# A change to a kernel

A Trainium2 kernel in raw Bass. Each change is traced through the code before it is run; then its result is given, and at the end why.

## The inputs

From the reference program:

~~~python
kernel_name = 'mk_audio_tower_d1_tok_audfeat1024_r4_1b0c00'
~~~

The reference program's inputs, by name, type and shape:

~~~text
x: float32 [16, 375, 256]
L0_tok_W: float32 [256, 768]
L0_tok_b: float32 [256]
L0_attn_Wi: float32 [768, 256]
L0_attn_conv_w: float32 [384, 1, 4]
L0_attn_conv_b: float32 [384]
L0_attn_Wg: float32 [768, 384]
L0_attn_bg: float32 [768]
L0_attn_forget_base: float32 [384]
L0_attn_Wo: float32 [256, 384]
L0_ffn_w1: float32 [1024, 256]
L0_ffn_b1: float32 [1024]
L0_ffn_w2: float32 [256, 1024]
L0_ffn_b2: float32 [256]
~~~

## The kernel

This version passes the check below. Parts that the changes do not touch are left out, as marked.

~~~python
from contextlib import ExitStack
import concourse.bass as bass
from concourse import mybir
ALU = mybir.AluOpType
ACT = mybir.ActivationFunctionType
F32 = mybir.dt.float32
F32R = mybir.dt.float32r
P = 128
NSEQ = 16
T_IN = 375
DIM = 256
SHIFTS = (0, 3, 6)
T = T_IN - SHIFTS[-1]
NH = 3
TP = T + 1
TT = 123
NT = T // TT
KX = DIM // P
HID = 384
KH = HID // P
FF = 1024
KF = FF // P
PART = ((0, 6), (6, 8))
LAST_PART = ((0, 2), (2, 4), (4, 6), (6, 8))
TAPS = 4
NJ = len(SHIFTS) * KX
NQ, NR = 41, 3
X_AT = (0, NR * (NQ + 1), 2 * NR * (NQ + 1))
DIRECT = 3
Y_TERMS = (4, 3, 1, 0, 2)
LN_EPS = 1e-5
BETA_EPS = 1e-6
GATE_C = -8.0
S_CONVW, S_CONVB, S_BG, S_BASE, S_B1 = 0, 12, 15, 21, 24
S_COLS = 32
WARM_UP, KEEP_WARM = 19, 12
SP_STEPS, SP_TERMS, SP_SPLIT = 20, 9, 2
BANK_FG = (7, 0, 1, 5, 6, 4)
BANK_FG_FIRST = (5, 6, 7, 4, 2, 3)
BANK_FG_SECOND = (5, 6, 7, 0, 1, 4)
BANK_T2 = (2, 3)
BANK_TOK = (7, 0, 1)
BANK_TOK_SECOND = (2, 3, 4)
BANK_E_FIRST = (5, 6, 4, 2, 3, 1, 5, 6)
BANK_E = (2, 3, 1, 5, 6, 4, 2, 3)
BANK_T1 = (7, 0)
BANK_T1_FIRST = (5, 6)
BANK_T1_SECOND = (0, 1)
BANK_ALPHA = (2, 3)
BANK_E_NEXT_LAST = (7, 0, 1, 2, 3, 5, 6, 4)
BANK_ATT_LAST = (7, 0, 1)
BANK_T2_LAST = (7, 0)
BANK_E_LAST = (6, 4, 1, 2, 3, 5, 6, 4)
BANK_FFN_LAST = {-2: (2, 3, 5), -1: (7, 0, 1)}
BANK_U = (7, 0, 1)
BANK_GATE = (2, 3, 4)
GATE_ORDER = (2, 0, 1)
BANK_ATT = (5, 6, 4)
BANK_FFN = 2
def need(eng, sem, value):
    if isinstance(value, int) and value <= 0:
        return
    eng.wait_ge(sem, value)
def parts(n):
    return LAST_PART if at(n, NSEQ - 2) or at(n, NSEQ - 1) else PART
def fg_banks(n):
    return BANK_FG_FIRST if at(n, 0) else BANK_FG_SECOND if at(n, 1) else BANK_FG
def tok_banks(n):
    return BANK_TOK_SECOND if at(n, 1) else BANK_TOK
def e_banks(n):
    return BANK_E_FIRST if at(n, 0) else BANK_E_NEXT_LAST if at(n, NSEQ - 2) else BANK_E_LAST if at(n, NSEQ - 1) else BANK_E
def at(i, k):
    return isinstance(i, int) and i == k
def tower(nc, xT, wtokT, wiT, wgT, woT, w1T, w2T, params, rows, out):
    with ExitStack() as ctx:
        def sb(name, shape, dt=F32):
            return ctx.enter_context(nc.sbuf_tensor(name, shape, dt))
        def sem(name):
            return ctx.enter_context(nc.semaphore(name))
        ps = ctx.enter_context(nc.psum_tensor("ps", [P, 8, 512], F32))
        gw_h, gw_l = sb("gw_h", [P, 5, KX, DIM], F32R), sb("gw_l", [P, 5, KX, DIM], F32R)
# ... lines 82 to 84 left out
        w1_sign = sb("w1_sign", [P, KX, FF], F32R)
# ... lines 86 to 107 left out
        xn = sb("xn", [P, NT, DIM])
# ... lines 109 to 114 left out
        xb_h, xb_l = sb("xb_h", [P, KX, TP], F32R), sb("xb_l", [P, KX, TP], F32R)
        uc = sb("uc", [P, 2, KH, T])
        stage_i = uc[:, :, :, :].rearrange("p s a b -> p (s a b)")[:, 0:KX * 2 * HID]
        u_h, u_l = sb("u_h", [P, KH, TP], F32R), sb("u_l", [P, KH, TP], F32R)
# ... lines 119 to 129 left out
        g_h, g_l = sb("g_h", [P, KF, T], F32R), sb("g_l", [P, KF, T], F32R)
        flat_gh, flat_gl = (a[:, :, :].rearrange("p a b -> p (a b)") for a in (g_h, g_l))
        tok_wh, tok_wl = (a[:, 0:NJ * DIM].rearrange("p (j o) -> p j o", j=NJ) for a in (flat_gh, flat_gl))
        x1_h, x1_l = (a[:, NJ * DIM:NJ * DIM + KX * T_IN].rearrange("p (a b) -> p a b", a=KX)
                      for a in (flat_gh, flat_gl))
        y0_h, y0_l = (a[:, NJ * DIM:NJ * DIM + KH * T] for a in (flat_gh, flat_gl))
        flat_uh, flat_ul = (a[:, :, :].rearrange("p a b -> p (a b)")[:, 0:KH * T] for a in (u_h, u_l))
        tok_raw = stage_a[:, 0:NJ * DIM].rearrange("p (j o) -> p j o", j=NJ)
        in_x = [sem("in_x0"), sem("in_x1")]
        in_tok = [sem("in_tok0"), sem("in_tok1")]
        in_wi, in_wg, in_wo = sem("in_wi"), sem("in_wg"), sem("in_wo")
        in_w1, in_w2, in_par, in_row = sem("in_w1"), sem("in_w2"), sem("in_par"), sem("in_row")
        out_stored = [sem("out_stored0"), sem("out_stored1")]
        consts_ready, ident_zero, ident_ready, pads_ready = (
            sem("consts_ready"), sem("ident_zero"), sem("ident_ready"), sem("pads_ready"))
# ... lines 145 to 153 left out
        tok_done, h_ready = sem("tok_done"), sem("h_ready")
# ... lines 155 to 159 left out
        tap0_ready, taps, u_hi, u_lo = sem("tap0_ready"), sem("taps"), sem("u_hi"), sem("u_lo")
        gate_ready = sem("gate_ready")
        fg_done, tanh_ready = sem("fg_done"), sem("tanh_ready")
        decay_ready, sq_ready, ln_ready, beta_ready = (
            sem("decay_ready"), sem("sq_ready"), sem("ln_ready"), sem("beta_ready"))
        v_ready, xt_ready, scanned, y_ready, y_hi, y_lo = (
            sem("v_ready"), sem("xt_ready"), sem("scanned"), sem("y_ready"), sem("y_hi"), sem("y_lo"))
        att_done, h2_ready = sem("att_done"), sem("h2_ready")
        xn2_ready, t2_done, xb_hi, xb_lo = sem("xn2_ready"), sem("t2_done"), sem("xb_hi"), sem("xb_lo")
        ff1_done, g_ready, g_hi, g_lo = sem("ff1_done"), sem("g_ready"), sem("g_hi"), sem("g_lo")
        ffn_done, ffn_scaled, outb_ready, out_ready = (
            sem("ffn_done"), sem("ffn_scaled"), sem("outb_ready"), sem("out_ready"))
        def raw(a):
            return a.bitcast(F32)
        def steps(body):
            for i in range(NSEQ):
                body(i, i % 2)
        def ffn_tile(n, t):
            if at(n, NSEQ - 2) or at(n, NSEQ - 1):
                return ps[0:TT, BANK_FFN_LAST[n - NSEQ][t], 0:DIM]
            return ps[0:TT, BANK_FFN:BANK_FFN + 2].rearrange("p b n -> p (b n)")[:, t * DIM:(t + 1) * DIM]
        def tok_before(n):
            return 3 * n if n <= DIRECT else 3 * DIRECT + 5 * (n - DIRECT)
        def delayed(a, k, d):
            at0 = X_AT[d % NR] + NR * (d // NR)
            return a[:, k, at0:at0 + TT]
        def delays(a, d):
            at0 = X_AT[d % NR] + NR * (d // NR)
            return a[:, :, at0:at0 + TT]
        def by_time(a):
            return a.rearrange("p (q s r) -> p q s r", s=NT, r=NR)
        def by_tile(a):
            return a.rearrange("p (s q r) -> p q s r", s=NT, r=NR)
        def y_before(n):
            return n if n <= 2 else 2 * n - 2
        def y_groups(n):
            return ((0, KH),) if n < 2 else ((0, 2), (2, KH))
        def gated_parts(n):
            return (y0_h, y0_l) if at(n, 0) else (flat_uh, flat_ul)
        def y_tile(y, k, t):
            return y[:, (t * KH + k) * TT:(t * KH + k + 1) * TT]
        def state_by_tile(a, b):
            flat = state[:, :, :].rearrange("p a b -> p (a b)")
            return flat.rearrange("p (m s r) -> p s m r", s=NT, r=NR)[:, :, a * NQ:b * NQ]
        def y_by_tile(y, a, b):
            return y.rearrange("p (s m r) -> p s m r", s=NT, r=NR)[:, :, a * NQ:b * NQ]
        def state_chunk_by_tile(c):
            return state[:, c].rearrange("p (q s r) -> p s q r", s=NT, r=NR)
        def y_chunk_by_tile(y, c):
            return y.rearrange("p (s c q r) -> p c s q r", s=NT, c=KH, r=NR)[:, c]
# ... lines 210 to 213 left out
        def exists(i):
            return not isinstance(i, int) or 0 <= i < NSEQ
# ... lines 216 to 218 left out
            def load(n, p):
                need(sp_eng, x_split, n - 1)
                sp_eng.dma_start(x_raw[:, p], xT[n]).then_inc(in_x[p], 16)
            def store(n, p):
                need(sp_eng, out_ready, n + 1)
                sp_eng.dma_start(out[n], outb[0:TT, p]).then_inc(out_stored[p], 16)
# ... lines 225 to 243 left out
            def body(i, p):
                if exists(i + 3):
                    load(i + 3, 1 - p)
                if exists(i - 1):
                    store(i - 1, 1 - p)
# ... lines 249 to 253 left out
        def _(pool):
# ... lines 255 to 264 left out
            def split_x(n, p):
                pool.wait_ge(x_hi, n + 1)
                hi, lo = (x1_h, x1_l) if at(n, 1) else (x_h[:, :, :], x_l[:, :, :])
                pool.tensor_tensor(lo, x_raw[:, p], raw(hi), ALU.subtract).then_inc(x_split, 1)
            def x_differences(n, p):
                pool.wait_ge(in_x[p], 8 * (n - p) + 16)
                pool.wait_ge(x_split, n)
                if n > DIRECT:
                    pool.wait_ge(h2_ready, 3 * (n - 3) + 1)
                x = x_raw[:, p]
                pool.tensor_tensor(v[:, 1], delays(x, 3), delays(x, 1), ALU.subtract).then_inc(x_diff, 1)
                pool.tensor_tensor(v[:, 2], delays(x, 4), delays(x, 2), ALU.subtract).then_inc(x_diff, 1)
                pool.tensor_tensor(v[:, 0], delays(x, 2), delays(x, 0), ALU.subtract).then_inc(x_diff, 1)
# ... lines 278 to 291 left out
            def rsqrt(n, which, tiles=slice(0, NT)):
                pool.wait_ge(veps_ready[which], norm_step(n, which, tiles))
                pool.tensor_tensor(rstd[which][0:TT, tiles], var_eps[which][0:TT, tiles], mhalf[0:TT, tiles],
                                   ALU.pow).then_inc(rstd_ready[which], 1)
            def residual(n, p):
                if at(n, 0):
                    pool.wait_ge(h2_ready, NT)
                else:
                    rsqrt(n, 1)
                    pool.wait_ge(xn2_ready, 3 * n + NT)
                    if n + 3 < NSEQ:
                        x_differences_late(n + 3, 1 - p)
                if at(n, 1):
                    pool.wait_ge(gw_lo, 3)
                if not at(n, 0) and not at(n, 1):
                    pool.wait_ge(out_stored[p], 8 * (n - p))
                for t in range(NT):
                    ins = pool.tensor_tensor(outb[0:TT, p, t], h[0:TT, n % NH, t], row[0:TT, 1], ALU.add)
                ins.then_inc(outb_ready, 1)
                if at(n, 0):
                    rsqrt(0, 1)
            def body(i, p):
                if at(i, 1):
                    residual(0, 0)
                    tok_sums()
                if at(i, 1):
                    rsqrt(2, 0, slice(0, 2))
                    rsqrt(2, 0, slice(2, NT))
                elif exists(i + 1) and not at(i, 0):
                    rsqrt(i + 1, 0)
                if at(i, 0):
                    split_x(2, p)
                if at(i, 1):
                    x_differences(3, 1)
                    x_differences_late(3, 1)
                if not at(i, 0) and exists(i + 2):
                    terms_low(i + 2)
                if not at(i, 0) and exists(i + 3):
                    x_differences(i + 3, 1 - p)
                if not at(i, 0):
                    residual(i, p)
                if exists(i - 1):
                    finish(i - 1, 1 - p)
            def finish(n, p):
                pool.wait_ge(outb_ready, n + 1)
                pool.wait_ge(ffn_scaled, n + 1)
                pool.tensor_tensor(outb[0:TT, p], outb[0:TT, p], ffn_s[0:TT], ALU.add).then_inc(out_ready, 1)
            def fold_w2():
# ... lines 340 to 373 left out
        def _(act):
# ... lines 375 to 378 left out
            def hi_part(dst, src, arrived):
                act.wait_ge(arrived, 16)
                act.activation(dst, src, ACT.Copy).then_inc(w_hi, 1)
# ... lines 382 to 418 left out
            def xa_parts(n, banks):
                for c in range(KX):
                    act.wait_ge(t1_done, 2 * n + c + 1)
                    if c == 0:
                        need(act, gi_done, 6 * n)
                    act.activation(by_time(xa_h[:, c, 0:T]), by_tile(ps[:, banks[c], 0:T]), ACT.Copy).then_inc(xa_hi, 1)
            def last_tap(n, chunks=range(KH)):
                for c in chunks:
                    act.wait_ge(gi_done, 6 * n + c + 1)
                    if c == 0:
                        need(act, v_ready, n - 1)
                        need(act, u_lo, 3 * n)
                    act.activation(uc[:, n % 2, c], ps[:, BANK_U[c], 0:T], ACT.Identity,
                                   scale=par[:, S_CONVW + TAPS * c + 3:S_CONVW + TAPS * c + 4],
                                   bias=par[:, S_CONVB + c:S_CONVB + c + 1]).then_inc(tap0_ready, 1)
            def gate_gelu(n, p, chunks=GATE_ORDER):
                act.wait_ge(gi_done, 6 * n + 2 * KH)
                need(act, y_ready, y_before(n - 1))
                for c in chunks:
                    act.activation(gate[:, p, c], ps[:, BANK_GATE[c], 0:T], ACT.Gelu).then_inc(gate_ready, 1)
            def u_parts(n, chunks=range(KH)):
                need(act, fg_done, 6 * n)
                need(act, att_done, 3 * n if n > 1 else 0)
                for c in chunks:
                    act.wait_ge(taps, 9 * n + 3 * (c + 1) if at(n, 0) or at(n, 1) else 9 * n + 6 + c + 1)
                    act.activation(u_h[:, c, 0:T], uc[:, n % 2, c], ACT.Copy).then_inc(u_hi, 1)
            def gates_tanh(n, ms=range(2 * KH)):
                for m in ms:
                    act.wait_ge(fg_done, 6 * n + m + 1)
                    if m == 0:
                        need(act, scanned, 3 * (n - 1))
                    if m == KH:
                        need(act, y_lo, y_before(n))
                    dst = decay[:, n % 2, m] if m < KH else state[:, m - KH]
                    act.activation(dst, ps[:, fg_banks(n)[m], 0:T], ACT.Tanh, scale=0.5,
                                   bias=half_bg[:, m:m + 1]).then_inc(tanh_ready, 1)
            def xb_parts(n, banks=BANK_T2):
                for c in range(KX):
                    act.wait_ge(t2_done, 2 * n + c + 1)
                    if c == 0:
                        need(act, ff1_done, 8 * n)
                    act.activation(xb_h[:, c, 0:T], ps[:, banks[c], 0:T], ACT.Copy).then_inc(xb_hi, 1)
            def decays(n):
                act.preload_act_table_set("natural_log_exp_and_others")
# ... lines 463 to 483 left out
            def ffn_gelu(n, half, chunks=None):
                for c in chunks or range(*parts(n)[half]):
                    act.wait_ge(ff1_done, 8 * n + c + 1)
                    if c == parts(n)[half][0]:
                        need(act, g_lo, 2 * n + 2 if at(n, NSEQ - 1) else 2 * n if at(n, NSEQ - 2) else 2 * n - 1 + half)
                    act.activation(g[:, c], ps[:, e_banks(n)[c], 0:T], ACT.Gelu, scale=alpha1[:, c:c + 1],
                                   bias=par[:, S_B1 + c:S_B1 + c + 1]).then_inc(g_ready, 1)
            def ffn_hi(n, half):
                a, b = parts(n)[half]
                act.wait_ge(g_ready, 8 * n + b)
                need(act, ffn_done, n)
                if at(n, 0) and half == 0:
                    act.wait_ge(tok_whole, 1)
                act.activation(g_h[:, a:b], g[:, a:b],
                               ACT.Copy).then_inc(g_hi, 1)
            def y_part_chunk(n, c):
                act.wait_ge(y_ready, y_before(n) + 1 + c)
                if c == 0:
                    act.wait_ge(att_done, 3 * n)
                act.activation(y_chunk_by_tile(flat_uh, c), state_chunk_by_tile(c), ACT.Copy).then_inc(y_hi, 1)
            def y_part(n):
                for k, (a, b) in enumerate(y_groups(n)):
                    act.wait_ge(y_ready, y_before(n) + k + 1)
                    if k == 0:
                        need(act, att_done, 3 * n)
                    act.activation(y_by_tile(gated_parts(n)[0], a, b), state_by_tile(a, b), ACT.Copy).then_inc(y_hi, 1)
# ... lines 510 to 535 left out
            def last(i, p):
                n = NSEQ - 1
                gates_tanh(n, range(KH))
                decays(n)
                act.preload_act_table_set("gelu_and_others")
                gates_tanh(n, range(KH, 2 * KH))
                ffn_gelu(n - 1, 0)
                ffn_hi(n - 1, 0)
                ffn_gelu(n - 1, 1, [2])
                y_part_chunk(n, 0)
                ffn_gelu(n - 1, 1, [3])
                y_part_chunk(n, 1)
                ffn_hi(n - 1, 1)
                y_part_chunk(n, 2)
                for part in (2, 3):
                    ffn_gelu(n - 1, part)
                    ffn_hi(n - 1, part)
            def body(i, p):
                if at(i, 0):
                    return first(i, p)
                if at(i, NSEQ - 1):
                    return last(i, p)
                if at(i, 1):
                    gates_tanh(i, range(KH, 2 * KH))
                    decays(i)
                    outer_weights((0, 0.5), 0)
                    xb_parts(i - 1)
                    outer_weights((2, 1.0), 2)
                    act.wait_ge(w_lo, 3)
                    act.wait_ge(alpha_ready, 1)
                else:
                    gates_tanh(i, range(KH))
                    decays(i)
                    act.preload_act_table_set("gelu_and_others")
                    gates_tanh(i, range(KH, 2 * KH))
                ffn_gelu(i - 1, 0, range(0, 3))
                xa_parts(i + 1, BANK_T1)
                ffn_gelu(i - 1, 0, range(3, 6))
                ffn_gelu(i - 1, 1)
                last_tap(i + 1, [0])
                y_part(i)
                ffn_hi(i - 1, 0)
                gate_gelu(i + 1, 1 - p, GATE_ORDER[:1])
                last_tap(i + 1, [1, 2])
                gate_gelu(i + 1, 1 - p, GATE_ORDER[1:])
                ffn_hi(i - 1, 1)
                if exists(i + 2):
                    terms_high(i + 2)
                u_parts(i + 1)
                if at(i, 1):
                    inner_weights()
# ... lines 587 to 594 left out
        def _(dve):
# ... lines 596 to 630 left out
            def flat(a):
                return a[:, :, :].rearrange("p a b -> p (a b)")
# ... lines 633 to 672 left out
            def x_combine(n, p):
                k = n - DIRECT
                dve.wait_ge(x_diff, 5 * k + 5)
                dve.scalar_tensor_tensor(out=v[:, 0:3:2], in0=v[:, 0:2], scalar=-2.0, in1=v[:, 1:3],
                                         op0=ALU.mult, op1=ALU.add).then_inc(x_terms, 1)
                dve.scalar_tensor_tensor(out=v[:, 3], in0=v[:, 3], scalar=-2.0, in1=v[:, 4],
                                         op0=ALU.mult, op1=ALU.add).then_inc(x_terms, 1)
                dve.wait_ge(x_terms, 3 * k + 2)
                dve.scalar_tensor_tensor(out=v[:, 4], in0=delays(x_raw[:, p], 1), scalar=-2.0, in1=v[:, 4],
                                         op0=ALU.mult, op1=ALU.add).then_inc(x_terms, 1)
# ... lines 683 to 718 left out
            def norm(n, p, which, xn, ready, transposed, tiles=slice(0, NT)):
                dve.wait_ge(rstd_ready[which], norm_step(n, which, tiles))
                need(dve, transposed, 2 * n)
                for t in range(NT)[tiles]:
                    dve.tensor_scalar(xn[0:TT, t], h[0:TT, n % NH, t], mean[which][0:TT, t:t + 1],
                                      rstd[which][0:TT, t:t + 1], ALU.subtract, ALU.mult).then_inc(ready, 1)
# ... lines 725 to 729 left out
            def conv(n, delays):
                for d in delays:
                    for c in range(KH):
                        if d == 1:
                            dve.wait_ge(tap0_ready, 3 * n + c + 1)
                        else:
                            dve.wait_ge(taps, 9 * n + 3 * (d - 2) + c + 1)
                        tap(n, c, d)
            def tap(n, c, d):
                w = S_CONVW + TAPS * c + 3 - d
                dve.scalar_tensor_tensor(out=uc[:, n % 2, c, d:T], in0=ps[:, BANK_U[c], 0:T - d],
                                         scalar=par[:, w:w + 1], in1=uc[:, n % 2, c, d:T],
                                         op0=ALU.mult, op1=ALU.add).then_inc(taps, 1)
            def conv_by_chunk(n):
                for c in range(KH):
                    if c == 2:
                        u_low(n, [0])
                    for d in range(1, TAPS):
                        if d == 1:
                            dve.wait_ge(tap0_ready, 3 * n + c + 1)
                        else:
                            dve.wait_ge(taps, 9 * n + 3 * c + d - 1)
                        tap(n, c, d)
                u_low(n, [1, 2])
            def u_low(n, chunks=range(KH)):
                for c in chunks:
                    dve.wait_ge(u_hi, 3 * n + c + 1)
                    dve.tensor_tensor(u_l[:, c, 0:T], uc[:, n % 2, c], raw(u_h[:, c, 0:T]), ALU.subtract).then_inc(u_lo, 1)
            def input_term(n):
                dve.wait_ge(tanh_ready, 6 * n + 6)
                dve.scalar_tensor_tensor(out=state[:, :, :], in0=state[:, :, :], scalar=1.0, in1=uc[:, n % 2],
                                         op0=ALU.add, op1=ALU.mult).then_inc(v_ready, 1)
            def xb_low(n, banks=BANK_T2):
                for c in range(KX):
                    dve.wait_ge(xb_hi, 2 * n + c + 1)
                    dve.tensor_tensor(xb_l[:, c, 0:T], ps[:, banks[c], 0:T], raw(xb_h[:, c, 0:T]),
                                      ALU.subtract).then_inc(xb_lo, 1)
            def scale_input(n, a=0, b=KH):
                if a == 0:
# ... lines 769 to 771 left out
                if b == KH:
                    ins.then_inc(xt_ready, 1)
            def recur(n, chunks=range(KH)):
                dve.wait_ge(xt_ready, n + 1)
                for c in chunks:
# ... lines 777 to 784 left out
            def y_low(n, k=0):
                a, b = y_groups(n)[k]
                dve.wait_ge(y_hi, y_before(n) + k + 1)
                yh, yl = gated_parts(n)
                dve.tensor_tensor(y_by_tile(yl, a, b), state_by_tile(a, b), y_by_tile(raw(yh), a, b),
                                  ALU.subtract).then_inc(y_lo, 1)
            def ffn_low(n, half):
                a, b = parts(n)[half]
                if at(n, NSEQ - 1) and half in (1, 2):
                    dve.wait_ge(g_hi_last, half)
                elif at(n, NSEQ - 1):
                    dve.wait_ge(g_hi, 2 * (n + 1) + (1 if half == 0 else 2))
                else:
                    dve.wait_ge(g_hi, 2 * n + half + 1)
                dve.tensor_tensor(g_l[:, a:b], g[:, a:b], raw(g_h[:, a:b]), ALU.subtract).then_inc(g_lo, 1)
            def add_att(n, p):
                banks = BANK_ATT_LAST if at(n, NSEQ - 1) else BANK_ATT
                for t in range(NT):
                    dve.wait_ge(att_done, 3 * n + t + 1)
                    dve.tensor_tensor(h[0:TT, n % NH, t], h[0:TT, n % NH, t], ps[0:TT, banks[t], 0:DIM],
                                      ALU.add).then_inc(h2_ready, 1)
                for t in range(NT):
                    dve.wait_ge(h2_ready, 3 * n + t + 1)
                    dve.bn_stats(stats[1][0:TT, t], h[0:TT, n % NH, t]).then_inc(bn_ready[1], 1)
                moments(n, 1)
            def scale_ffn(n):
                dve.wait_ge(ffn_done, n + 1)
                need(dve, out_ready, n)
                for t in range(NT):
                    ins = dve.tensor_tensor(ffn_s[0:TT, t], ffn_tile(n, t), alpha2[0:TT, :], ALU.mult)
                ins.then_inc(ffn_scaled, 1)
# ... lines 816 to 846 left out
            def last(i, p):
                n = NSEQ - 1
                for c in range(KH):
                    dve.wait_ge(decay_ready, 3 * n + c + 1)
                    ins = dve.tensor_tensor(beta[:, c], decay[:, n % 2, c], decay[:, n % 2, c], ALU.mult)
                ins.then_inc(sq_ready, 1)
                xb_low(n - 1)
                def input_chunk(c):
                    dve.wait_ge(tanh_ready, 6 * n + KH + c + 1)
                    dve.scalar_tensor_tensor(out=state[:, c], in0=state[:, c], scalar=1.0, in1=uc[:, n % 2, c],
                                             op0=ALU.add, op1=ALU.mult).then_inc(v_ready, 1)
                def scale_chunk(c):
                    if c == 0:
                        dve.wait_ge(beta_ready, n + 1)
# ... lines 861 to 866 left out
                def gated_chunk(c):
                    dve.wait_ge(scanned, 3 * n + 1 + c)
                    if c == 0:
                        dve.wait_ge(gate_ready, 3 * n + 3)
                    dve.tensor_tensor(state[:, c], state[:, c], gate[:, p, c], ALU.mult).then_inc(y_ready, 1)
                def low_chunk(c):
                    dve.wait_ge(y_hi, y_before(n) + 1 + c)
                    dve.tensor_tensor(y_chunk_by_tile(flat_ul, c), state_chunk_by_tile(c),
                                      y_chunk_by_tile(raw(flat_uh), c), ALU.subtract).then_inc(y_lo, 1)
                input_chunk(0)
                input_chunk(1)
# ... lines 878 to 884 left out
                gated_chunk(1)
                scan_chunk(2)
                low_chunk(0)
                gated_chunk(2)
                low_chunk(1)
                low_chunk(2)
                ffn_low(n - 1, 0)
                add_att(n, p)
                ffn_low(n - 1, 1)
                norm(n, p, 1, xn, xn2_ready, t2_done)
                ffn_low(n - 1, 2)
                ffn_low(n - 1, 3)
            def body(i, p):
                if at(i, 0):
                    return first(i, p)
                if at(i, NSEQ - 1):
                    return last(i, p)
                if at(i, 1):
                    input_term(i)
                    add_tok(2, 0, (0,))
                    add_att(0, 0)
                    add_tok(2, 0, (1,))
                    norm(0, 0, 1, xn, xn2_ready, t2_done)
                    moments(2, 0, slice(0, 2))
                    add_tok(2, 0, (2,))
                    xb_low(0)
                else:
                    tok_outputs(i + 1, 0)
                    tok_outputs(i + 1, 1)
                    moments(i + 1, 0)
                    xb_low(i - 1)
                    norm(i + 1, 1 - p, 0, xn, xn1_ready, t1_done)
                if at(i, 1):
                    moments(2, 0, slice(2, NT))
                    norm(2, 0, 0, xn, xn1_ready, t1_done, slice(0, 2))
                    norm(2, 0, 0, xn, xn1_ready, t1_done, slice(2, NT))
                if not at(i, 1):
                    input_term(i)
                scale_input(i, 0, 2)
                scale_input(i, 2, 3)
                if at(i, 1):
                    recur(i, range(0, 1))
                    xa_low(i + 1, BANK_T1)
                    recur(i, range(1, KH))
                    gated(i, p)
                    x_combine(3, 1)
                    y_low(i)
                else:
                    xa_low(i + 1, BANK_T1)
                    recur(i, range(0, 2))
                    gated(i, p, 0)
                    recur(i, range(2, KH))
                    gated(i, p, 1)
                    y_low(i, 0)
                    y_low(i, 1)
                    if exists(i + 2):
                        x_combine(i + 2, p)
                ffn_low(i - 1, 0)
                conv(i + 1, (1,))
                ffn_low(i - 1, 1)
                conv(i + 1, (2, 3))
                u_low(i + 1)
                if at(i, 1):
                    mix_weights()
                    mixed_low()
                add_att(i, p)
                norm(i, p, 1, xn, xn2_ready, t2_done)
                scale_ffn(i - 1)
# ... lines 953 to 973 left out
        def _(pe):
            def split_product(acc, pairs, first=True, last=True):
                for k, (a, b) in enumerate(pairs):
                    ins = pe.matmul(acc, a, b, start=(first and k == 0), stop=(last and k == len(pairs) - 1))
                return ins
            def busy(bank, n):
                for _ in range(n):
                    pe.matmul(ps[:, bank, 0:P], ones[:, :], ones[:, :], start=True, stop=True)
# ... lines 982 to 1033 left out
            def transposes(n, xn, ready, banks, done):
                for t in range(NT):
                    pe.wait_ge(ready, 3 * n + t + 1)
                    for c in range(KX):
                        ins = pe.transpose(ps[:, banks[c], t * TT:(t + 1) * TT], xn[0:TT, t, c * P:(c + 1) * P],
                                           ident[0:TT, 0:TT])
                        if t == NT - 1:
                            ins.then_inc(done, 1)
            def B(n, prev, ms=range(2 * KH)):
                for m in ms:
                    held = {2: 5, 3: 3, 4: 4, 5: 2} if at(prev, 0) else {2: 2, 3: 6, 4: 7, 5: 5}
                    if exists(prev) and m in held:
                        pe.wait_ge(g_ready, 8 * prev + held[m] + 1)
                    if at(n, 0) and m >= KH:
                        pe.wait_ge(h_ready, NT + m - KH + 1)
                    if at(n, 1) and m in (0, 3, 4):
                        pe.wait_ge(tanh_ready, m + 2 if m else KH)
                    bank = BANK_U[m] if m < KH else BANK_GATE[m - KH]
                    f0 = HID + m * P if m < KH else (m - KH) * P
                    for k in range(KX):
                        wh, wl = wi_h[:, k, f0:f0 + P], wi_l[:, k, f0:f0 + P]
                        if m == 0:
                            pe.wait_ge(xa_lo, 2 * n + k + 1)
                        ins = split_product(ps[:, bank, 0:TP], [(wh, xa_h[:, k]), (wl, xa_h[:, k]), (wh, xa_l[:, k])],
                                            k == 0, k == KX - 1)
                    ins.then_inc(gi_done, 1)
            def gate_part(n, m, k):
                wh, wl = wg_h[:, k, m * P:(m + 1) * P], wg_l[:, k, m * P:(m + 1) * P]
                return split_product(ps[:, fg_banks(n)[m], 0:TP], [(wh, u_h[:, k]), (wl, u_h[:, k]), (wh, u_l[:, k])],
                                     k == 0, k == KH - 1)
            def C_forget(n):
                if at(n, 0) or at(n, 1):
                    for k in range(KH):
                        pe.wait_ge(u_lo, 3 * n + k + 1)
                        for m in range(KH):
                            if k == KH - 1:
                                gate_part(n, m, k).then_inc(fg_done, 1)
                            else:
                                gate_part(n, m, k)
                    return
                for m in range(KH):
                    for k in range(KH):
                        if m == 0:
                            pe.wait_ge(u_lo, 3 * n + k + 1)
                        ins = gate_part(n, m, k)
                    ins.then_inc(fg_done, 1)
            def C_input(n, ms=range(KH, 2 * KH)):
                for m in ms:
                    if at(n, 0):
                        pe.wait_ge(gate_ready, m - KH + 1)
                    elif at(n, 1):
                        if m == 2 * KH - 1:
                            pe.wait_ge(gate_ready, 3 * n + 1)
                    else:
                        pe.wait_ge(h2_ready, 3 * (n - 1) + (m - KH) + 1)
                    for k in range(KH):
                        ins = gate_part(n, m, k)
                    ins.then_inc(fg_done, 1)
            def D(n, prev):
                banks = BANK_ATT_LAST if at(n, NSEQ - 1) else BANK_ATT
                for t in range(NT):
                    if at(n, 0):
                        pe.wait_ge(tanh_ready, 6 + (1, 2, 6)[t])
                    elif at(n, NSEQ - 1):
                        pe.wait_ge(g_ready, 8 * prev + t + 1)
                        if t == 0:
                            busy(banks[0], KEEP_WARM)
                    elif t < 2:
                        pe.wait_ge(g_ready, 8 * prev + (7 if at(prev, 0) else 4) + t)
                    else:
                        pe.wait_ge(gate_ready, 3 * (n + 1) + 1)
                    for k in range(KH):
                        if t == 0 and at(n, NSEQ - 1):
                            pe.wait_ge(y_lo, y_before(n) + 1 + k)
                        elif t == 0 and k in [a for a, b in y_groups(n)]:
                            pe.wait_ge(y_lo, y_before(n) + 1 + (k > 0))
                        yh, yl = (y_tile(y, k, t) for y in gated_parts(n))
                        ins = split_product(ps[0:TT, banks[t], 0:DIM],
                                            [(yh, wo_h[:, k]), (yh, wo_l[:, k]), (yl, wo_h[:, k])],
                                            k == 0, k == KH - 1)
                    ins.then_inc(att_done, 1)
            def E_steady(n, chunks):
                for c in chunks:
                    if c == 2:
                        pe.wait_ge(h_ready, 3 * DIRECT + 8 * (n + 3 - DIRECT))
                    elif c in (3, 4, 5):
                        pe.wait_ge(tanh_ready, 6 * (n + 1) + c + 1)
                    elif c >= 6:
                        pe.wait_ge(g_ready, 8 * n + c - 5)
                    for k in range(KX):
                        if c == 0:
                            pe.wait_ge(xb_lo, 2 * n + k + 1)
                        w = w1_sign[:, k, c * P:(c + 1) * P]
                        ins = split_product(ps[:, e_banks(n)[c], 0:TP], [(w, xb_h[:, k]), (w, xb_l[:, k])],
                                            k == 0, k == KX - 1)
                    ins.then_inc(ff1_done, 1)
            def E(n, half):
                for c in range(*parts(n)[half]):
                    if at(n, NSEQ - 2):
                        held = {0: 1, 1: 2, 2: 3, 5: 4, 6: 5, 7: 6}
                        if c in held:
                            pe.wait_ge(tanh_ready, 6 * (n + 1) + held[c])
                    elif c < 3 and exists(n + 1):
                        pe.wait_ge(tanh_ready, 6 * (n + 1) + 4 + c)
                    if at(n, NSEQ - 1) and c == 3:
                        pe.wait_ge(ffn_scaled, n)
                    if c == 5 and exists(n + 2):
                        pe.wait_ge(h_ready, 9 if at(n, 0) else 3 * DIRECT + 8 * (n + 3 - DIRECT))
                    if c >= 6 and not at(n, NSEQ - 2):
                        pe.wait_ge(g_ready, 8 * n + c - 5)
                    for k in range(KX):
                        if c == 0:
                            pe.wait_ge(xb_lo, 2 * n + k + 1)
                        w = w1_sign[:, k, c * P:(c + 1) * P]
                        ins = split_product(ps[:, e_banks(n)[c], 0:TP], [(w, xb_h[:, k]), (w, xb_l[:, k])],
                                            k == 0, k == KX - 1)
                    ins.then_inc(ff1_done, 1)
            def ffn_pairs(t, a, b):
                return [(gp[:, c, t * TT:(t + 1) * TT], w2_sign[:, c]) for c in range(a, b) for gp in (g_h, g_l)]
            def F(n):
                if exists(n + 2):
                    pe.wait_ge(gate_ready, 3 * (n + 2) + 3)
                for k, (a, b) in enumerate(parts(n)):
                    pe.wait_ge(g_lo, 2 * n + k + 1)
                    for t in (0, 2):
                        split_product(ffn_tile(n, t), ffn_pairs(t, a, b), a == 0, b == KF)
                split_product(ffn_tile(n, 1), ffn_pairs(1, 0, KF)).then_inc(ffn_done, 1)
            def F_high(n, k):
                a, b = parts(n)[k]
                pe.wait_ge(g_hi, 2 * n + k + 1)
                for t in range(NT):
                    if k == 0:
                        pe.wait_ge(g_ready, 8 * n + 4 + t)
                    split_product(ffn_tile(n, t), [(g_h[:, c, t * TT:(t + 1) * TT], w2_sign[:, c]) for c in range(a, b)],
                                  k == 0, False)
            def F_low(n, k):
                a, b = parts(n)[k]
                pe.wait_ge(g_lo, 2 * n + k + 1)
                for t in range(NT):
                    ins = split_product(ffn_tile(n, t),
                                        [(g_l[:, c, t * TT:(t + 1) * TT], w2_sign[:, c]) for c in range(a, b)],
                                        False, b == KF)
                if b == KF:
                    ins.then_inc(ffn_done, 1)
# ... lines 1178 to 1200 left out
            pe.wait_ge(wi_lo, 1)
            pe.wait_ge(pads_ready, 4)
            B(0, -1)
            pe.wait_ge(wg_lo, KH)
            pe.wait_ge(pads_ready, 6)
            def body(i, p):
                if at(i, 0):
                    C_forget(0)
                    transposes(1, xn, xn1_ready, BANK_T1_SECOND, t1_done)
                    C_input(0, [KH])
                    B(1, -1, range(KH))
                    C_input(0, [KH + 1, KH + 2])
                    B(1, -1, range(KH, 2 * KH))
                    return
                if at(i, NSEQ - 1):
                    C_forget(i)
                    C_input(i, [KH])
                    pe.wait_ge(ffn_scaled, i - 1)
                    transposes(i - 1, xn, xn2_ready, BANK_T2, t2_done)
                    C_input(i, [KH + 1, KH + 2])
                    for part in range(len(parts(i - 1))):
                        E(i - 1, part)
                    D(i, i - 1)
                    F_high(i - 1, 0)
                    F_high(i - 1, 1)
                    F_low(i - 1, 0)
                    F_high(i - 1, 2)
                    F_high(i - 1, 3)
                    transposes(i, xn, xn2_ready, BANK_T2_LAST, t2_done)
                    for k in (1, 2, 3):
                        F_low(i - 1, k)
                    return
                C_forget(i)
                if at(i, 1):
                    C_input(i)
                    pe.wait_ge(consts_ready, 3)
                    pe.wait_ge(folded, 4)
                    pe.wait_ge(gate_ready, 6)
                    for c in range(KF):
                        ins = pe.matmul(ps[:, BANK_ALPHA[0], 2 * c:2 * c + 2], stage_a[:, c * P:(c + 1) * P],
                                        ones[:, 0:2], start=True, stop=True)
                    ins.then_inc(alpha_sum, 1)
                    pe.matmul(ps[:, BANK_ALPHA[1], 0:DIM], ones[:, :], stage_b[:, 0:DIM], start=True,
                              stop=True).then_inc(alpha_sum, 1)
                    pe.wait_ge(w_lo, 3)
                    A(2, (0,))
                    D(0, -1)
                    A(2, (1, 2))
                    pe.wait_ge(alpha_ready, 2)
                    transposes(0, xn, xn2_ready, BANK_T2, t2_done)
                    E(0, 0)
                    transposes(2, xn, xn1_ready, BANK_T1, t1_done)
                    E(0, 1)
                else:
                    A(i + 1)
                    pe.wait_ge(ffn_scaled, i - 1)
                    transposes(i - 1, xn, xn2_ready, BANK_T2, t2_done)
                    C_input(i)
                    E_steady(i - 1, range(0, 4))
                    transposes(i + 1, xn, xn1_ready, BANK_T1, t1_done)
                    E_steady(i - 1, range(4, 8))
                B(i + 1, i - 1)
                D(i, i - 1)
                F(i - 1)
            steps(body)
            n = NSEQ - 1
            for part in range(len(parts(n))):
                E(n, part)
            F_last(n, range(0, 4))
def chunked(a, k):
    import numpy as np
    return np.ascontiguousarray(a.reshape(k, P, a.shape[1]).transpose(1, 0, 2).reshape(P, k * a.shape[1]))
def kernel(x, L0_tok_W, L0_tok_b, L0_attn_Wi, L0_attn_conv_w, L0_attn_conv_b, L0_attn_Wg, L0_attn_bg,
# ... lines 1274 to 1277 left out
    def cols(v):
        return np.asarray(v).reshape(-1, P).T
# ... lines 1280 to 1294 left out
    args = [nc.dram_tensor(name, a.shape, F32, kind="ExternalInput").ap() for name, a in arrays.items()]
    out = nc.dram_tensor("out", (NSEQ, TT, NT, DIM), F32, kind="ExternalOutput").ap()
# ... lines 1297 to 1301 left out
~~~

## The check

Each version is built for the chip and then run in the instruction-level simulator with its race detector on. The run must end, and the outputs must be finite and agree with the reference within bounds. A version can fail by a data race, a semaphore race, a deadlock, NaN or inf, wrong values, a read of memory that it has not written, or a refusal by the build. The simulator fills memory that was never written with NaN and refuses most reads of bytes that still belong to an earlier tile.

## Change 1, to the kernel above

~~~diff
--- before.py
+++ after.py
@@ -33,7 +33,7 @@
 GATE_C = -8.0
 S_CONVW, S_CONVB, S_BG, S_BASE, S_B1 = 0, 12, 15, 21, 24
 S_COLS = 32
-WARM_UP, KEEP_WARM = 19, 12
+WARM_UP = 19
 SP_STEPS, SP_TERMS, SP_SPLIT = 20, 9, 2
 BANK_FG = (7, 0, 1, 5, 6, 4)
 BANK_FG_FIRST = (5, 6, 7, 4, 2, 3)
@@ -133,6 +133,8 @@
         x1_h, x1_l = (a[:, NJ * DIM:NJ * DIM + KX * T_IN].rearrange("p (a b) -> p a b", a=KX)
                       for a in (flat_gh, flat_gl))
         y0_h, y0_l = (a[:, NJ * DIM:NJ * DIM + KH * T] for a in (flat_gh, flat_gl))
+        u15_h, u15_l = (a[:, :, :, :].rearrange("p j k d -> p (j k d)")[:, 0:KH * TP].rearrange("p (a b) -> p a b", a=KH)
+                        for a in (gw_h, gw_l))
         flat_uh, flat_ul = (a[:, :, :].rearrange("p a b -> p (a b)")[:, 0:KH * T] for a in (u_h, u_l))
         tok_raw = stage_a[:, 0:NJ * DIM].rearrange("p (j o) -> p j o", j=NJ)
         in_x = [sem("in_x0"), sem("in_x1")]
@@ -190,6 +192,8 @@
             return a.rearrange("p (q s r) -> p q s r", s=NT, r=NR)
         def by_tile(a):
             return a.rearrange("p (s q r) -> p q s r", s=NT, r=NR)
+        def u_terms(n):
+            return (u15_h, u15_l) if at(n, NSEQ - 1) else (u_h, u_l)
         def y_before(n):
             return n if n <= 2 else 2 * n - 2
         def y_groups(n):
@@ -330,6 +334,10 @@
                     x_differences(i + 3, 1 - p)
                 if not at(i, 0):
                     residual(i, p)
+                if at(i, NSEQ - 2):
+                    pool.wait_ge(tok_done, tok_before(NSEQ))
+                    for padded in (u15_h, u15_l):
+                        pool.memset(raw(padded[:, :, T:TP]), 0.0).then_inc(pads_ready, 1)
                 if exists(i - 1):
                     finish(i - 1, 1 - p)
             def finish(n, p):
@@ -438,10 +446,13 @@
                     act.activation(gate[:, p, c], ps[:, BANK_GATE[c], 0:T], ACT.Gelu).then_inc(gate_ready, 1)
             def u_parts(n, chunks=range(KH)):
                 need(act, fg_done, 6 * n)
-                need(act, att_done, 3 * n if n > 1 else 0)
+                if at(n, NSEQ - 1):
+                    act.wait_ge(tok_done, tok_before(NSEQ))
+                else:
+                    need(act, att_done, 3 * n if n > 1 else 0)
                 for c in chunks:
-                    act.wait_ge(taps, 9 * n + 3 * (c + 1) if at(n, 0) or at(n, 1) else 9 * n + 6 + c + 1)
-                    act.activation(u_h[:, c, 0:T], uc[:, n % 2, c], ACT.Copy).then_inc(u_hi, 1)
+                    act.wait_ge(taps, 9 * n + 3 * (c + 1) if at(n, 0) or at(n, 1) or at(n, NSEQ - 1) else 9 * n + 6 + c + 1)
+                    act.activation(u_terms(n)[0][:, c, 0:T], uc[:, n % 2, c], ACT.Copy).then_inc(u_hi, 1)
             def gates_tanh(n, ms=range(2 * KH)):
                 for m in ms:
                     act.wait_ge(fg_done, 6 * n + m + 1)
@@ -540,15 +551,14 @@
                 act.preload_act_table_set("gelu_and_others")
                 gates_tanh(n, range(KH, 2 * KH))
                 ffn_gelu(n - 1, 0)
-                ffn_hi(n - 1, 0)
-                ffn_gelu(n - 1, 1, [2])
+                ffn_gelu(n - 1, 1)
                 y_part_chunk(n, 0)
-                ffn_gelu(n - 1, 1, [3])
+                ffn_gelu(n - 1, 2, [4])
                 y_part_chunk(n, 1)
-                ffn_hi(n - 1, 1)
+                ffn_gelu(n - 1, 2, [5])
                 y_part_chunk(n, 2)
-                for part in (2, 3):
-                    ffn_gelu(n - 1, part)
+                ffn_gelu(n - 1, 3)
+                for part in range(len(LAST_PART)):
                     ffn_hi(n - 1, part)
             def body(i, p):
                 if at(i, 0):
@@ -574,6 +584,15 @@
                 ffn_gelu(i - 1, 1)
                 last_tap(i + 1, [0])
                 y_part(i)
+                if at(i, NSEQ - 2):
+                    last_tap(i + 1, [1, 2])
+                    u_parts(i + 1, [0, 1])
+                    gate_gelu(i + 1, 1 - p, GATE_ORDER[:1])
+                    u_parts(i + 1, [2])
+                    gate_gelu(i + 1, 1 - p, GATE_ORDER[1:])
+                    ffn_hi(i - 1, 0)
+                    ffn_hi(i - 1, 1)
+                    return
                 ffn_hi(i - 1, 0)
                 gate_gelu(i + 1, 1 - p, GATE_ORDER[:1])
                 last_tap(i + 1, [1, 2])
@@ -754,7 +773,8 @@
             def u_low(n, chunks=range(KH)):
                 for c in chunks:
                     dve.wait_ge(u_hi, 3 * n + c + 1)
-                    dve.tensor_tensor(u_l[:, c, 0:T], uc[:, n % 2, c], raw(u_h[:, c, 0:T]), ALU.subtract).then_inc(u_lo, 1)
+                    uh, ul = u_terms(n)
+                    dve.tensor_tensor(ul[:, c, 0:T], uc[:, n % 2, c], raw(uh[:, c, 0:T]), ALU.subtract).then_inc(u_lo, 1)
             def input_term(n):
                 dve.wait_ge(tanh_ready, 6 * n + 6)
                 dve.scalar_tensor_tensor(out=state[:, :, :], in0=state[:, :, :], scalar=1.0, in1=uc[:, n % 2],
@@ -888,8 +908,9 @@
                 gated_chunk(2)
                 low_chunk(1)
                 low_chunk(2)
+                scale_ffn(n - 2)
+                add_att(n, p)
                 ffn_low(n - 1, 0)
-                add_att(n, p)
                 ffn_low(n - 1, 1)
                 norm(n, p, 1, xn, xn2_ready, t2_done)
                 ffn_low(n - 1, 2)
@@ -939,6 +960,13 @@
                     y_low(i, 1)
                     if exists(i + 2):
                         x_combine(i + 2, p)
+                if at(i, NSEQ - 2):
+                    conv_by_chunk(i + 1)
+                    add_att(i, p)
+                    norm(i, p, 1, xn, xn2_ready, t2_done)
+                    ffn_low(i - 1, 0)
+                    ffn_low(i - 1, 1)
+                    return
                 ffn_low(i - 1, 0)
                 conv(i + 1, (1,))
                 ffn_low(i - 1, 1)
@@ -1059,10 +1087,11 @@
                     ins.then_inc(gi_done, 1)
             def gate_part(n, m, k):
                 wh, wl = wg_h[:, k, m * P:(m + 1) * P], wg_l[:, k, m * P:(m + 1) * P]
-                return split_product(ps[:, fg_banks(n)[m], 0:TP], [(wh, u_h[:, k]), (wl, u_h[:, k]), (wh, u_l[:, k])],
+                uh, ul = u_terms(n)
+                return split_product(ps[:, fg_banks(n)[m], 0:TP], [(wh, uh[:, k]), (wl, uh[:, k]), (wh, ul[:, k])],
                                      k == 0, k == KH - 1)
             def C_forget(n):
-                if at(n, 0) or at(n, 1):
+                if at(n, 0) or at(n, 1) or at(n, NSEQ - 1):
                     for k in range(KH):
                         pe.wait_ge(u_lo, 3 * n + k + 1)
                         for m in range(KH):
@@ -1096,8 +1125,6 @@
                         pe.wait_ge(tanh_ready, 6 + (1, 2, 6)[t])
                     elif at(n, NSEQ - 1):
                         pe.wait_ge(g_ready, 8 * prev + t + 1)
-                        if t == 0:
-                            busy(banks[0], KEEP_WARM)
                     elif t < 2:
                         pe.wait_ge(g_ready, 8 * prev + (7 if at(prev, 0) else 4) + t)
                     else:
@@ -1162,7 +1189,9 @@
                 a, b = parts(n)[k]
                 pe.wait_ge(g_hi, 2 * n + k + 1)
                 for t in range(NT):
-                    if k == 0:
+                    if k == 0 and t < 2:
+                        pe.wait_ge(ffn_scaled, n)
+                    elif k == 0:
                         pe.wait_ge(g_ready, 8 * n + 4 + t)
                     split_product(ffn_tile(n, t), [(g_h[:, c, t * TT:(t + 1) * TT], w2_sign[:, c]) for c in range(a, b)],
                                   k == 0, False)
@@ -1213,13 +1242,16 @@
                     B(1, -1, range(KH, 2 * KH))
                     return
                 if at(i, NSEQ - 1):
+                    pe.wait_ge(pads_ready, 8)
                     C_forget(i)
                     C_input(i, [KH])
-                    pe.wait_ge(ffn_scaled, i - 1)
+                    pe.wait_ge(ffn_scaled, i - 2)
                     transposes(i - 1, xn, xn2_ready, BANK_T2, t2_done)
                     C_input(i, [KH + 1, KH + 2])
                     for part in range(len(parts(i - 1))):
                         E(i - 1, part)
+                    pe.wait_ge(g_ready, 8 * (i - 1) + 5)
+                    F(i - 2)
                     D(i, i - 1)
                     F_high(i - 1, 0)
                     F_high(i - 1, 1)
@@ -1261,7 +1293,8 @@
                     E_steady(i - 1, range(4, 8))
                 B(i + 1, i - 1)
                 D(i, i - 1)
-                F(i - 1)
+                if not at(i, NSEQ - 2):
+                    F(i - 1)
             steps(body)
             n = NSEQ - 1
             for part in range(len(parts(n))):
~~~

### Trace

Step 1. The diff, in order.
- Constants: `KEEP_WARM` goes.
- `u15_h, u15_l`: views of `gw_h, gw_l`, 3*370 = 1110 of 2560 words per partition. `u_terms` selects them at n = 15.
- Pool i = 14: wait on `tok_done`, two pad memsets, `pads_ready` +2.
- ACT `u_parts`: new waits and destination for n = 15. ACT `last`: gelus first, then `ffn_hi`. ACT body i = 14: reordered `last_tap`, `u_parts`, `gate_gelu`, `ffn_hi`.
- DVE `u_low`: new buffers. `last`: `scale_ffn(13)` arrives, `add_att(15)` moves earlier. Body i = 14: `conv_by_chunk(15)`, early `add_att(14)`, no `scale_ffn`.
- PE: `gate_part` and `C_forget` for 15; `busy` removed from `D`; `F_high` waits on `ffn_scaled`; i = 15 waits on `pads_ready` 8 and on `ffn_scaled` 13 instead of 14, and runs `F(13)` after E(14); i = 14 omits F(13).

Step 2. Is u15 written before it is read, and after the last reader of gw? `tok_before(16)` = 9 + 5*13 = 74. `A(i + 1)` at i = 14 is the last A in the printed loop; its body is left out, but tok_done 74 is by definition the count after sequence 15. Both `u_parts(15)` and the Pool memsets wait for 74. ACT writes columns 0..368 and Pool writes column 369 of each of three chunks, so the writes are disjoint. PE waits for u_lo 46..48 and `pads_ready` 8; 6 + 2 = 8. All 370 columns are written before `C_forget(15)`.

Step 3. Can Pool reach the memset before PE needs it? `residual(14, 0)` waits for xn2_ready 45, given by `norm(14)` on DVE at i = 14, then for `out_stored[0]` 112, seven even stores through n = 12. The memsets precede `finish(13)`, which needs ffn_scaled 14. PE's pads wait therefore does not depend on the postponed scale, and no cycle forms.

Step 4. `conv_by_chunk(15)`: chunk c yields taps up to 135 + 3(c+1); `u_parts` waits for exactly that. DVE asks for u_hi 46 before chunk 2; ACT supplies it after all `last_tap` calls and tap 138. tap0_ready 48 comes from `last_tap(15, [1, 2])`, which precedes u_parts. These counts close.

Step 5. Does i = 15 deadlock? `F(13)` needs g_lo 28 from `ffn_low(13, 1)` at the end of DVE i = 14, and g_ready 117, chunks 0..4 of n = 14. ACT runs `y_part_chunk(15, 0)` before chunk 4; that needs the first gated chunk, while DVE reaches `scale_ffn(13)` only after the low chunks. `D(15)` follows F(13), but y_hi does not depend on D(15), only on att_done 45. `ffn_hi(14)` needs ffn_done 14, from F(13). `F_high(14, 0)` needs ffn_scaled 14, and `scale_ffn(13)` waits for ffn_done 14 and out_ready 13. `finish(13)` then runs before `residual(15)` asks for store 13. The chain runs to its end.

Step 6. Banks of the moved F(13). `ffn_tile(13, t)` lies in banks 2 and 3. E(14) puts c = 3 in bank 2 and c = 4 in bank 3; g_ready 117 covers both gelus. `F_high(14)` uses banks (2, 3, 5): ffn_scaled 14 covers the first two, g_ready 118 covers c = 5 in bank 5. E(15) c = 3 keeps its ffn_scaled 15 wait. These uses are ordered.

Step 7. Banks 2 and 3 before that. At i = 14, `B(15, 13)` writes gate chunks 0, 1, 2 to `BANK_GATE = (2, 3, 4)`. ACT reads them in `gate_gelu(15, ...)`, order (2, 0, 1). The next PE write to banks 2 and 3 was formerly F(13), which waits for gate_ready 3*15+3 = 48. Now F(13) is gone from i = 14, and the next write is `transposes(14, xn, xn2_ready, BANK_T2, t2_done)`, with `BANK_T2 = (2, 3)`. Formerly it waited for ffn_scaled 14, implying F(13) and gate_ready 48. Now it waits for ffn_scaled 13, a scale of n = 12 finished at i = 13. What orders it after the gelus of chunks 0 and 1?

Step 8. Candidates, one by one.
- `D(14)` t = 2 waits for gate_ready 3*15+1 = 46: only chunk 2, bank 4.
- `C_forget(15)` waits for u_lo 48, which follows u_hi 48. On ACT, `u_parts(i + 1, [2])` stands before `gate_gelu(i + 1, 1 - p, GATE_ORDER[1:])`, so u_hi 48 says nothing of gelus 47 and 48.
- `C_input(15, [KH])` waits for h2_ready 43: `add_att(14)` on DVE, after conv_by_chunk and att_done.
- `transposes` waits for xn2_ready 43..45: `norm(14)`, after Pool's rsqrt. DVE's first wait on later ACT work, g_hi in `ffn_low(13, 0)`, comes after norm(14).
- `pads_ready` 8 follows `residual(14)`, which waits for veps, xn2, stores, then tok_done; none comes from the late gelus.
- tanh_ready of n = 15 would imply them through ACT's order, but PE first waits for it in E(14), after the transposes; `gate_ready` 48 is waited for inside F(13), later still.

Step 9. Could left-out lines order it? `moments` lies on the path to the rstd; its body is not printed, and nothing shown gives it a reason to wait on gates. The printed `transposes` has one wait, on `ready`. So PE writes bank 2 and then bank 3 while nothing makes ACT's Gelu reads of those banks complete. The Trainium skill's PSUM page states that a TensorE write and a ScalarE read of one bank and quadrant must be kept apart by semaphore, since the hardware does not arbitrate. In time the gelus probably finish first, as add_att, statistics and norm stand between; that is timing and not an order.

Step 10. Remaining places. Removing `busy` removes only filler matmuls on bank 7 that t = 0 of D overwrites with start. `u_h` as y of 15 waits for att_done 45. Operands are ordinary: a Pool memset in SBUF, ACT writes to F32R views. No further fault appears.

Step 11. Weighing: the counts and cycles close, and the values should come out right on the likely timing. The one open access is transposes(14) into banks 2 and 3 against `gate_gelu(15, (0, 1))`, whose former order came through ffn_scaled 14 and F(13)'s gate wait. A race detector that follows semaphores should report it, so the forecast is a data race on PSUM.

Verdict before the run: it fails with a data race (chance of passing: 14 in 100).

### Result

The version failed with a data race.

~~~text
PsumBankConflict: PSUM bank conflict (core 0): PE WRITE(ps) and the earlier Activation READ(ps) both use PSUM bank 2, partitions 0-31, and nothing orders them: the earlier instruction is Activation instruction #584 and engine PE is only synchronized with Activation instructions through #583.
Prior Instruction I-1916 : ACT Activation wait:S[y_ready]>=26 out=[dt.float32@gate_set+1107:[[2214, 128], [1, 369]]] in=[dt.float32@ps_set+1024:[[4096, 128], [1, 369]], 0, 1, 0] func=ActivationFunctionType.Gelu  update:S[gate_ready]++1
Current Instruction I-8393 :  PE Matmult wait:S[xn2_ready]>=43 out=[dt.float32@ps_set+1024:[[4096, 128], [1, 123]]] in=[dt.float32@ident_set:[[128, 123], [1, 123]], dt.float32@xn_set:[[768, 123], [1, 128]]] start_tensor_calc=True stop_tensor_calc=True is_transpose=True tile_size=(128, 128) tile_position=(0, 0) 
~~~

## Trying a fix

Step 7 found it: PE's `transposes(14)` writes bank 2 at xn2_ready 43; Activation #584 is the first gelu of `gate_gelu(15, GATE_ORDER[1:])`, and #583 is `u_parts(15, [2])`. Bank 3 has the same gap. PE must wait for gate_ready 48 before these transposes.

~~~diff
--- before.py
+++ after.py
@@ -1247,4 +1247,5 @@
                     C_input(i, [KH])
                     pe.wait_ge(ffn_scaled, i - 2)
+                    pe.wait_ge(gate_ready, 3 * i + 3)
                     transposes(i - 1, xn, xn2_ready, BANK_T2, t2_done)
                     C_input(i, [KH + 1, KH + 2])
~~~

At i = 15 the value is 48, the count after all three gelus, so both banks are covered. Those gelus need gi_done 96 and y_ready 26, supplied at i = 14 or before, so no cycle forms. `C_forget(15)` writes bank 1 after u_lo 46, but pads_ready 8 already follows norm(14) and all taps. A hidden fault in the postponed F(13) or in left-out lines remains the main risk. Chance of passing: 86 in 100.

The patched version passed the check.

The patched version passed in the simulator and was not run on a chip. The pass bears out that the added wait closes no cycle. The patch cures the fault: `gate_ready` 48 counts all three gelus, so banks 2 and 3 are both covered. It gives up only the overlap of `transposes(14)` with a late gelu and keeps the whole change. The same wait inside F(13) is now redundant.

## Why change 1 failed

Before the change, F(13) at i = 14 carried this order: its `gate_ready` wait for 3*(13+2)+3 = 48 stood on PE's queue before the next write of banks 2 and 3.

The rule is in the Trainium skill's PSUM page: a TensorE write and a ScalarE access in one bank and quadrant need a semaphore. The chip does not arbitrate; an overlap would raise PSUM_COLLISION, and the read can return wrong data.

The trace in hindsight. The forecast was right. Step 7 found the lost wait and step 8 closed the other routes. Recounted and found correct: 74, 8, 112, 138, 117, 118 and 48. Step 2 rested on the left-out body of `A` for the count 74, and step 9 on the left-out `moments`; the message bears the latter out, since PE is synchronized only through #583. The first run stopped at this conflict; the patched version ran to its end with outputs within bounds, which agrees with steps 5 and 11 on the deadlock and the values.

To carry over. When a block of matmuls moves later on the PE queue, list the waits inside it and check, for each PSUM bank that they protected, that the PE writes now in front of the block are still ordered after the earlier ScalarE and VectorE accesses to the same bank and quadrant.
